# A change to a kernel

A Trainium2 kernel in Tile for eight cores. Each change is traced through the code before it is run; then its result is given, and at the end why.

## The inputs

From the reference program:

~~~python
kernel_name = 'mk_recurrent_d1_jaxref_r8_7c90e2'
~~~

The reference program's inputs, by name, type and shape, before any split over the cores:

~~~text
L0_attn_x: bfloat16 [4, 1024, 256]
L0_attn_q_w: bfloat16 [256, 256]
L0_attn_q_b: bfloat16 [256]
L0_attn_k_w: bfloat16 [256, 256]
L0_attn_k_b: bfloat16 [256]
L0_attn_v_w: bfloat16 [256, 256]
L0_attn_v_b: bfloat16 [256]
L0_attn_o_w: bfloat16 [256, 256]
L0_attn_o_b: bfloat16 [256]
L0_ffn_gate_w: bfloat16 [256, 8]
L0_ffn_fc1_w: bfloat16 [8, 256, 256]
L0_ffn_fc1_b: bfloat16 [8, 256]
L0_ffn_fc2_w: bfloat16 [8, 256, 256]
L0_ffn_fc2_b: bfloat16 [8, 256]
L0_ffn_alpha: bfloat16 [8]
~~~

## The kernel

This version passes the check below.

~~~python
from contextlib import ExitStack
import concourse.bass as bass
from concourse import mybir
F32 = mybir.dt.float32
BF16 = mybir.dt.bfloat16
U32 = mybir.dt.uint32
ACTF = mybir.ActivationFunctionType
ALU = mybir.AluOpType
ENG = mybir.EngineType
AX = mybir.AxisListType
SHIFT = 25.0
HI = 75.0
LO = 68.0
EPS = 1e-5
def input_shard_spec():
    return {"L0_attn_x": (("core_a", "core_b"), None, None)}
def kernel(tc, ins, outs):
    nc = tc.nc
    out = outs[0]
    x = ins["L0_attn_x"]
    with ExitStack() as st:
        st.enter_context(nc.allow_low_precision(reason="bf16 operands, fp32 accumulation"))
        st.enter_context(nc.allow_non_contiguous_dma(reason="small bias loads"))
        sb = st.enter_context(tc.sbuf_pool(name="sb", bufs=1))
        wk = st.enter_context(tc.sbuf_pool(name="wk", bufs=2))
        lnp = st.enter_context(tc.sbuf_pool(name="lnp", bufs=4))
        pb = st.enter_context(tc.sbuf_pool(name="pb", bufs=10))
        big = st.enter_context(tc.psum_pool(name="big", bufs=3))
        sm = st.enter_context(tc.psum_pool(name="sm", bufs=1))
        dram = st.enter_context(tc.tile_pool(name="dr", bufs=1, space=bass.MemoryType.DRAM))
        st.enter_context(tc.manual_schedule(
            engines={ENG.PE, ENG.Activation, ENG.DVE, ENG.Pool, ENG.SP}))
        xr = x[0].rearrange("(j p) d -> p j d", p=128)
        xa = sb.tile([128, 8, 256], BF16, name="xa")
        wnat = {n: sb.tile([128, 2, 256], BF16, name=f"w{n}n") for n in "qkvo"}
        qraw = sb.tile([1, 4, 4, 16], BF16, name="qraw")
        kraw = sb.tile([1, 4, 4, 16], BF16, name="kraw")
        vcol = sb.tile([128, 2], BF16, name="vcol")
        obraw = sb.tile([1, 256], BF16, name="obraw")
        qA = sb.tile([128, 4, 4, 32], BF16, name="qA")
        kA = sb.tile([128, 4, 4, 32], BF16, name="kA")
        qR = sb.tile([128, 128], BF16, name="qR")
        kR = sb.tile([128, 128], BF16, name="kR")
        gwt = sb.tile([128, 2, 8], BF16, name="gwt")
        f1 = sb.tile([128, 8, 2, 256], BF16, name="f1")
        f2 = sb.tile([128, 8, 2, 256], BF16, name="f2")
        fb1 = sb.tile([128, 8, 2], BF16, name="fb1")
        alp = sb.tile([128, 8], BF16, name="alp")
        def load_x(eng, t):
            js = slice(2 * t, 2 * t + 2)
            eng.dma_start(out=xa[:, js, :], in_=xr[:, js, :])
        def load_w(eng, n):
            eng.dma_start(
                out=wnat[n][:],
                in_=ins[f"L0_attn_{n}_w"][:, :].rearrange("(c p) d -> p c d", p=128),
            )
        def load_f(eng, t_, n, e):
            eng.dma_start(
                out=t_[:, e : e + 4],
                in_=ins[f"L0_ffn_{n}_w"][e : e + 4].rearrange("e (c p) i -> p e c i", p=128),
            )
        epst = sb.tile([128, 1], F32, name="epst")
        nc.vector.memset(epst[:], EPS)
        dum = sb.tile([128, 1], F32, name="dum")
        nc.scalar.activation(out=dum[:], in_=epst[:], func=ACTF.Sqrt, bias=epst[:])
        load_x(nc.sync, 0)
        load_w(nc.sync, "q")
        load_x(nc.sync, 1)
        load_w(nc.sync, "k")
        nc.sync.dma_start(
            out=qraw[:], in_=ins["L0_attn_q_b"][:].rearrange("(o t g d) -> o t g d", o=1, t=4, g=4)
        )
        nc.sync.dma_start(
            out=kraw[:], in_=ins["L0_attn_k_b"][:].rearrange("(o t g d) -> o t g d", o=1, t=4, g=4)
        )
        load_x(nc.sync, 2)
        load_x(nc.sync, 3)
        load_w(nc.sync, "v")
        nc.sync.dma_start(
            out=gwt[:], in_=ins["L0_ffn_gate_w"][:, :].rearrange("(c p) e -> p c e", p=128)
        )
        def iota(ap, pat, base=0, cm=0):
            nc.gpsimd.iota(ap, pat, base=base, channel_multiplier=cm,
                           allow_small_or_imprecise_dtypes=True)
        pidx = sb.tile([128, 1], F32, name="pidx")
        idc = sb.tile([128, 128], F32, name="idc")
        jlo = sb.tile([128, 128], F32, name="jlo")
        irow = sb.tile([33, 128], F32, name="irow")
        thr = sb.tile([128, 1], F32, name="thr")
        par = sb.tile([128, 8], F32, name="par")
        hsrc = sb.tile([128, 2], F32, name="hsrc")
        wqT = sb.tile([128, 2, 16, 32], BF16, name="wqT")
        wkT = sb.tile([128, 2, 16, 32], BF16, name="wkT")
        VA = sb.tile([128, 8, 16, 32], BF16, name="VA")
        ones = sb.tile([128, 128], BF16, name="ones")
        cmb = sb.tile([128, 4, 32], BF16, name="cmb")
        cT = sb.tile([128, 4, 128], BF16, name="cT")
        fb2 = sb.tile([128, 256], BF16, name="fb2")
        obr = sb.tile([128, 256], BF16, name="obr")
        ident = sb.tile([128, 128], BF16, name="ident")
        hv = sb.tile([128, 1], F32, name="hv")
        perm = sb.tile([128, 128], BF16, name="perm")
        mA = sb.tile([128, 128], BF16, name="mA")
        eye = sb.tile([128, 2, 128], BF16, name="eye")
        r64 = sb.tile([128, 2], F32, name="r64")
        iota(pidx[:], [[0, 1]], cm=1)
        iota(idc[:], [[1, 128]])
        iota(jlo[:, 0:64], [[2, 64]])
        iota(jlo[:, 64:128], [[2, 64]], base=1)
        nc.gpsimd.memset(wqT[:], 0.0)
        nc.vector.memset(hsrc[:, 0:1], 0.0)
        nc.vector.memset(hsrc[:, 1:2], 1.0)
        warmt = sb.tile([128, 512], BF16, name="warmt")
        nc.vector.memset(warmt[:], 0.0)
        nc.vector.memset(qA[:], 0.0)
        nc.vector.memset(kA[:], 0.0)
        nc.vector.memset(qR[:], 0.0)
        nc.vector.memset(kR[:], 0.0)
        nc.vector.memset(qR[0:1, :], 1.0)
        nc.vector.memset(kR[0:1, :], 1.0)
        nc.vector.memset(qA[0:1, :, :, 0:1], 1.0)
        nc.vector.memset(qA[0:1, :, :, 18:19], 1.0)
        nc.vector.memset(qA[32:33, :, :, 17:18], 1.0)
        nc.vector.memset(kA[0:1, :, :, 17:18], 1.0)
        nc.vector.memset(kA[0:1, :, :, 18:19], -SHIFT)
        nc.vector.memset(kA[32:33, :, :, 0:1], -1.0)
        nc.vector.tensor_scalar(out=ident[:], in0=idc[:], scalar1=pidx[:], scalar2=None,
                                op0=ALU.is_equal)
        iota(irow[:], [[2, 128]])
        nc.gpsimd.memset(wkT[:], 0.0)
        nc.gpsimd.memset(VA[:, :, :, 0:1], 1.0)
        nc.gpsimd.memset(VA[:, :, :, 17:32], 0.0)
        for g in range(4):
            iota(thr[32 * g : 32 * g + 32, :], [[0, 1]], cm=4)
        for g in range(2):
            iota(r64[64 * g : 64 * g + 64, :], [[64, 2]], cm=1)
        iota(par[:], [[1, 8]])
        nc.gpsimd.memset(ones[:], 1.0)
        nc.gpsimd.memset(cmb[:], 0.0)
        nc.gpsimd.memset(cT[:], 0.0)
        nc.gpsimd.memset(fb2[:], 0.0)
        nc.gpsimd.memset(obr[:], 0.0)
        every = sb.tile([128, 4, 8, 256], BF16, name="every")
        cc = st.enter_context(
            tc.collective(replica_groups=[list(range(8))], shared_outs=[every[:]], sems=3)
        )
        pid = nc.partition_id()
        h = pid % 2
        xo = sb.tile([128, 4, 256], BF16, name="xo")
        xor = x[0].rearrange("(t p h) d -> h p t d", t=4, p=128, h=2)
        nc.sync.dma_start(out=xo[:], in_=xor[bass.ds(h, 1)][0])
        load_f(nc.sync, f1, "fc1", 0)
        nc.sync.dma_start(out=vcol[:], in_=ins["L0_attn_v_b"][:].rearrange("(c p) -> p c", p=128))
        nc.sync.dma_start(out=obraw[:], in_=ins["L0_attn_o_b"][:].partition_broadcast(1))
        nc.sync.dma_start(
            out=fb1[:], in_=ins["L0_ffn_fc1_b"][:, :].rearrange("e (c p) -> p e c", p=128)
        )
        load_f(nc.sync, f1, "fc1", 4)
        nc.sync.dma_start(out=alp[:], in_=ins["L0_ffn_alpha"][:].partition_broadcast(128))
        load_w(nc.sync, "o")
        nc.sync.dma_start(out=fb2[0:8, :], in_=ins["L0_ffn_fc2_b"][:, :])
        load_f(nc.sync, f2, "fc2", 0)
        load_f(nc.sync, f2, "fc2", 4)
        def c_perm():
            nc.vector.tensor_copy(out=hv[:], in_=hsrc[:, bass.ds(h, 1)])
            nc.vector.tensor_scalar(out=jlo[:, 0:64], in0=jlo[:, 0:64], scalar1=hv[:],
                                    scalar2=None, op0=ALU.add)
            nc.vector.tensor_scalar(out=jlo[:, 64:128], in0=jlo[:, 64:128], scalar1=hv[:],
                                    scalar2=None, op0=ALU.subtract)
            nc.vector.tensor_scalar(out=perm[:], in0=jlo[:], scalar1=pidx[:], scalar2=None,
                                    op0=ALU.is_equal)
        def c_rows():
            nc.vector.tensor_copy(out=qR[32:33, :], in_=jlo[32:33, :])
            nc.vector.tensor_scalar(out=kR[32:33, :], in0=irow[32:33, :], scalar1=hv[32:33, :],
                                    scalar2=None, op0=ALU.add)
            nc.vector.tensor_copy(out=qA[0:1, :, :, 1:17], in_=qraw[:])
            nc.vector.tensor_scalar(out=kA[0:1, :, :, 1:17], in0=kraw[:], scalar1=0.25,
                                    scalar2=None, op0=ALU.mult)
        def mask_consts():
            for b in range(2):
                nc.vector.tensor_scalar(out=eye[:, b, :], in0=idc[:], scalar1=r64[:, b : b + 1],
                                        scalar2=None, op0=ALU.is_equal)
            th2 = sb.tile([128, 1], F32, name="th2")
            nc.vector.tensor_scalar(out=th2[:], in0=r64[:, 0:1], scalar1=2.0, scalar2=hv[:],
                                    op0=ALU.mult, op1=ALU.add)
            nc.vector.tensor_scalar(out=mA[:], in0=jlo[:], scalar1=th2[:], scalar2=-1.0e30,
                                    op0=ALU.is_gt, op1=ALU.mult)
        sel = sb.tile([128, 2, 32], BF16, name="sel")
        inv = sb.tile([128, 4, 2, 8], F32, name="inv")
        lov = sb.tile([128, 4, 2], F32, name="lov")
        mN = sb.tile([128, 2, 128], BF16, name="mN")
        mpad = sb.tile([128, 4, 4, 32], BF16, name="mpad")
        gm = sb.tile([128, 4, 8], F32, name="gm")
        mx0 = sb.tile([128, 2, 4, 4], F32, name="mx0")
        mx11 = sb.tile([128, 2], F32, name="mx11")
        gsqs = {}
        def guard_memsets():
            nc.gpsimd.memset(sel[:], 0.0)
            for g in range(4):
                nc.gpsimd.memset(sel[32 * g : 32 * g + 32, 0, g : g + 1], 1.0)
            nc.gpsimd.memset(inv[:], 0.0)
            for i in range(2, 8):
                for J in range(i + 1):
                    if (i, J) != (2, 1):
                        lim = HI + SHIFT + max(0, 128 * (i - J) - 127)
                        nc.gpsimd.memset(inv[:, i // 2, i % 2, J : J + 1], 1.0 / (lim * lim))
            nc.gpsimd.memset(lov[:, 0], 0.0)
            nc.gpsimd.memset(lov[:, 1:4], 1.0 / (LO - SHIFT))
            nc.gpsimd.memset(mpad[:], 0.0)
        def guard_consts():
            d1 = sb.tile([128, 2], F32, name="gd1")
            nc.vector.tensor_scalar(out=d1[:, 0:1], in0=thr[:], scalar1=4.0, scalar2=None,
                                    op0=ALU.is_ge)
            nc.vector.tensor_scalar(out=d1[:, 1:2], in0=thr[:], scalar1=64.0, scalar2=d1[:, 0:1],
                                    op0=ALU.is_le, op1=ALU.mult)
            nc.vector.tensor_scalar(out=sel[:, 0], in0=sel[:, 0], scalar1=d1[:, 1:2], scalar2=None,
                                    op0=ALU.mult)
            nc.vector.tensor_scalar(out=sel[:, 1], in0=sel[:, 0], scalar1=-1.0, scalar2=None,
                                    op0=ALU.mult)
        def guard_sq(t):
            gsq = gsqs[t] = sb.tile([128, 4, 512], BF16, name=f"gsq{t}")
            js = slice(2 * t, 2 * t + 2)
            q = QT[:, :, js, :].rearrange("p t j c -> p t (j c)")
            nc.gpsimd.tensor_tensor(out=gsq[:, :, 0:256], in0=q, in1=q, op=ALU.mult)
            e = nc.vector if t == 3 else nc.gpsimd
            e.tensor_tensor(out=gsq[:, :, 256:384], in0=KT[t][:], in1=KT[t][:], op=ALU.mult)
            for j in range(2):
                e.tensor_tensor(
                    out=gsq[:, :, 384 + 64 * j : 448 + 64 * j], in0=QT[:, :, 2 * t + j, 0:64],
                    in1=KT[t][:, :, 64 * j : 64 * j + 64], op=ALU.mult)
        def guard_pe(t):
            tag = "mm" if t % 2 else "oacc"
            gp = sm.tile([128, 4, 128], F32, name=tag, tag=tag)
            for s_, a, b in ((0, 0, 3), (1, 3, 4)):
                for T in range(4):
                    nc.tensor.matmul(
                        out=gp[32 * T : 32 * T + 32, a:b, :], lhsT=sel[:, s_, :],
                        rhs=gsqs[t][:, T, 128 * a : 128 * b], start=s_ == 0, stop=True,
                        tile_position=(0, 32 * T), skip_group_check=True)
            nc.vector.tensor_reduce(out=gm[:, t, :], in_=gp[:].rearrange("p a (b c) -> p (a b) c", b=2), axis=AX.X,
                                    op=ALU.max)
        def guard_flag():
            cs = sb.tile([128, 74], F32, name="cs")
            q2 = sb.tile([128, 4, 2], F32, name="q2")
            c4 = cs[:, 0:64].rearrange("p (t b j) -> p t b j", t=4, b=2)
            bc = [128, 4, 2, 8]
            nc.vector.tensor_reduce(out=q2[:], in_=gm[:, :, 0:4].rearrange("p t (j b) -> p t j b", b=2),
                                    axis=AX.X, op=ALU.max)
            nc.vector.tensor_tensor(out=cs[:, 64:72].rearrange("p (t b) -> p t b", b=2),
                                    in0=gm[:, :, 6:8], in1=lov[:], op=ALU.mult)
            nc.vector.tensor_tensor(
                out=c4, in0=gm[:, :, 4:6].unsqueeze(3).to_broadcast(bc),
                in1=q2[:].rearrange("p t j -> p (t j)").unsqueeze(1).unsqueeze(1).to_broadcast(bc),
                op=ALU.mult)
            nc.vector.tensor_tensor(out=cs[:, 73:74], in0=mx11[:, 0:1], in1=mx11[:, 1:2], op=ALU.max)
            nc.vector.tensor_tensor(out=c4, in0=c4, in1=inv[:], op=ALU.mult)
            nc.vector.tensor_scalar(out=cs[:, 73:74], in0=cs[:, 73:74], scalar1=HI + 128.0,
                                    scalar2=None, op0=ALU.is_gt)
            nc.vector.tensor_reduce(out=cs[:, 72:73], in_=cs[:, 0:72], axis=AX.X, op=ALU.max)
            vio = sb.tile([128, 1], BF16, name="vio")
            nc.vector.tensor_scalar(out=vio[:], in0=cs[:, 72:73], scalar1=1.0,
                                    scalar2=cs[:, 73:74], op0=ALU.is_gt, op1=ALU.add)
            fp = sm.tile([1, 1], F32, name="oacc", tag="oacc")
            nc.tensor.matmul(out=fp[:], lhsT=vio[:], rhs=ones[:, 0:1], start=True, stop=True)
            f = sb.tile([1, 1], U32, name="flag")
            nc.vector.tensor_scalar(out=f[:], in0=fp[:], scalar1=1.0, scalar2=None, op0=ALU.min)
            return f
        def max_half(t, J, gp, mx):
            s_ = big.tile([128, 2, 512], F32, name="big", tag="big")
            for T in range(4):
                for g2 in range(2):
                    g = 2 * gp + g2
                    nc.tensor.matmul(
                        out=s_[:, g2, 128 * T : 128 * T + 128],
                        lhsT=KT[t][32 * g : 32 * g + 32, T, :],
                        rhs=QT[32 * g : 32 * g + 32, T, J, :], start=T == 0,
                        stop=T == 3 and J < 2 * t, tile_position=(32 * g, 0),
                        skip_group_check=True)
            if J >= 2 * t:
                for g2 in range(2):
                    r = slice(64 * g2, 64 * g2 + 64)
                    nc.tensor.matmul(
                        out=s_[:, g2, :].rearrange("p (t c) -> p t c", t=4),
                        lhsT=eye[r, J - 2 * t, :],
                        rhs=mA[r, :].unsqueeze(1).to_broadcast([64, 4, 128]),
                        start=False, stop=True, tile_position=(64 * g2, 0), skip_group_check=True)
            nc.vector.tensor_reduce(
                out=mx[:, J, 2 * gp : 2 * gp + 2, :],
                in_=s_[:].rearrange("p g (t c) -> p g t c", t=4), axis=AX.X, op=ALU.max)
        def pair_max(gp):
            s_ = big.tile([128, 2, 512], F32, name="big", tag="big")
            for T in range(4):
                for g2 in range(2):
                    g = 2 * gp + g2
                    nc.tensor.matmul(
                        out=s_[:, g2, 64 * T : 64 * T + 64],
                        lhsT=QT[32 * g : 32 * g + 32, T, 1, :],
                        rhs=KT[1][32 * g : 32 * g + 32, T, 0:64], start=T == 0, stop=T == 3,
                        tile_position=(32 * g, 0), skip_group_check=True)
            nc.vector.tensor_reduce(out=mx11[:, gp : gp + 1], in_=s_[:, :, 0:256], axis=AX.XY,
                                    op=ALU.max)
        def max_apply(t, mx, kp):
            m = mx[:, 0]
            if t:
                nc.vector.tensor_scalar(out=m, in0=m, scalar1=-256.0 * t, scalar2=None, op0=ALU.add)
            for J in range(1, 2 * t + 2):
                r = slice(64 if J == 2 * t + 1 else 0, 128)
                nc.vector.scalar_tensor_tensor(
                    out=mx[r, 0], in0=mx[r, J], scalar=128.0 * J - 256.0 * t, in1=mx[r, 0],
                    op0=ALU.add, op1=ALU.max)
            nc.vector.tensor_scalar(out=mpad[:, :, :, 18].rearrange("p t g -> p g t"), in0=m,
                                    scalar1=-1.0, scalar2=None, op0=ALU.mult)
            for T in range(4):
                nc.tensor.matmul(out=kp[:, T, :], lhsT=mpad[:, T].rearrange("p g d -> p (g d)"),
                                 rhs=ident[:], start=True, stop=True)
            nc.vector.tensor_tensor(out=KT[t][:], in0=KT[t][:], in1=kp, op=ALU.add)
        def true_max(t):
            nb = 2 * t + 2
            mx = sb.tile([128, nb, 4, 4], F32, name=f"mx{t}")
            for g in range(4):
                for T in range(4):
                    for J in range(0, nb, 4):
                        n = min(4, nb - J)
                        s_ = sm.tile([128, n, 128], F32, name="oacc", tag="oacc")
                        nc.tensor.matmul(
                            out=s_[:], lhsT=KT[t][32 * g : 32 * g + 32, T, :],
                            rhs=QT[32 * g : 32 * g + 32, T, J : J + n, :], start=True, stop=True,
                            tile_position=(32 * g, 0))
                        if J + n == nb:
                            nc.vector.tensor_tensor(out=s_[:, n - 2 : n, :], in0=s_[:, n - 2 : n, :],
                                                    in1=mN[:], op=ALU.add)
                        nc.vector.tensor_reduce(out=mx[:, J : J + n, g, T], in_=s_[:], axis=AX.X,
                                                op=ALU.max)
            kp = sm.tile([128, 4, 128], F32, name="oacc", tag="oacc")
            max_apply(t, mx, kp[:])
        def if_flag(f):
            rv = nc.values_load(f[0:1, 0:1], engines=[ENG.PE, ENG.DVE], min_val=0, max_val=1)
            with tc.If(rv == 1):
                tok = sb.tile([128, 2], F32, name="tok")
                nc.vector.tensor_scalar(out=tok[:, 0:1], in0=pidx[:], scalar1=2.0, scalar2=hv[:],
                                        op0=ALU.mult, op1=ALU.add)
                nc.vector.tensor_scalar(out=tok[:, 1:2], in0=tok[:, 0:1], scalar1=-128.0, scalar2=None,
                                        op0=ALU.add)
                for b in range(2):
                    nc.vector.tensor_scalar(out=mN[:, b, :], in0=jlo[:], scalar1=tok[:, b : b + 1],
                                            scalar2=-1.0e30, op0=ALU.is_gt, op1=ALU.mult)
                for t in (1, 2, 3):
                    true_max(t)
        CQ = sb.tile([128, 4, 128], F32, name="CQ")
        CK = sb.tile([128, 4, 128], F32, name="CK")
        def cq_ck():
            for A, r, C, tag in ((qA, qR, CQ, "mm"), (kA, kR, CK, "oacc")):
                cp = sm.tile([128, 4, 128], F32, name=tag, tag=tag)
                for T in range(4):
                    nc.tensor.matmul(out=cp[:, T, :], lhsT=A[:, T].rearrange("o g d -> o (g d)"),
                                     rhs=r[:], start=True, stop=True)
                nc.scalar.activation(out=C[:], in_=cp[:], func=ACTF.Copy)
        wvT = sb.tile([128, 2, 256], BF16, name="wvT")
        woT = sb.tile([128, 2, 256], BF16, name="woT")
        def wtrans(n):
            tag = "mm" if n in "q" else "oacc"
            ps = sm.tile([128, 2, 256], BF16, name=tag, tag=tag)
            for oc in range(2):
                for kc in range(2):
                    nc.tensor.transpose(
                        out=ps[:, kc, oc * 128 : (oc + 1) * 128],
                        in_=wnat[n][:, oc, kc * 128 : (kc + 1) * 128],
                        identity=ident[:],
                    )
            return ps
        def wev(n, ps):
            if n in "qk":
                nc.scalar.activation(
                    out=(wqT if n == "q" else wkT)[:, :, :, 1:17],
                    in_=ps[:].rearrange("p c (h d) -> p c h d", d=16),
                    func=ACTF.Copy, scale=1.0 if n == "q" else 0.25,
                )
            else:
                if n == "v":
                    nc.scalar.activation(out=wvT[:], in_=ps[:], func=ACTF.Copy)
                else:
                    nc.vector.tensor_copy(out=woT[:], in_=ps[:])
        def fold_bias():
            bp = sm.tile([1, 256], F32, name="mm", tag="mm")
            for kc in range(2):
                nc.tensor.matmul(out=bp[:], lhsT=vcol[:, kc : kc + 1], rhs=woT[:, kc, :],
                                 start=kc == 0, stop=kc == 1)
            nc.vector.tensor_tensor(out=obr[0:1, :], in0=bp[:], in1=obraw[:], op=ALU.add)
        xn = sb.tile([128, 8, 256], BF16, name="xn")
        xnT = sb.tile([128, 2, 8, 128], BF16, name="xnT")
        QT = sb.tile([128, 4, 8, 128], BF16, name="QT")
        KT = [sb.tile([128, 4, 128], BF16, name=f"KT{t}") for t in range(4)]
        lnb = {}
        mvs = sb.tile([128, 8, 2], F32, name="mvs")
        def ln_stats(t):
            st6 = lnp.tile([128, 2, 6], F32, name="st6")
            mv = mvs[:, 2 * t : 2 * t + 2, :]
            rs = lnp.tile([128, 2], F32, name="rs")
            for i in range(2):
                nc.vector.bn_stats(out=st6[:, i, :], in_=xa[:, 2 * t + i, :])
            for i in range(2):
                nc.vector.bn_aggr(out=mv[:, i, :], in_=st6[:, i, :])
            nc.scalar.activation(out=rs[:], in_=mv[:, :, 1], func=ACTF.Sqrt, bias=epst[:])
            lnb[t] = (mv, rs)
        def ln_apply(t):
            mv, rs = lnb[t]
            nc.vector.reciprocal(out=rs[:], in_=rs[:])
            for i in range(2):
                nc.vector.tensor_scalar(
                    out=xn[:, 2 * t + i, :], in0=xa[:, 2 * t + i, :], scalar1=mv[:, i, 0:1],
                    scalar2=rs[:, i : i + 1], op0=ALU.subtract, op1=ALU.mult,
                )
        def trans(t):
            ps = big.tile([128, 2, 2, 128], F32, name="big", tag="big")
            for kc in range(2):
                for i in range(2):
                    nc.tensor.matmul(
                        out=ps[:, kc, i, :], lhsT=xn[:, 2 * t + i, kc * 128 : (kc + 1) * 128],
                        rhs=perm[:], start=True, stop=True,
                    )
            nc.scalar.activation(out=xnT[:, :, 2 * t : 2 * t + 2, :], in_=ps[:], func=ACTF.Copy)
        qps = {}
        kvs = {}
        def q_mm(t):
            qp = qps[t] = big.tile([128, 4, 256], F32, name="big", tag="big")
            for T in range(4):
                for kc in range(2):
                    nc.tensor.matmul(
                        out=qp[:, T, :], lhsT=wqT[:, kc, 4 * T : 4 * T + 4, :],
                        rhs=xnT[:, kc, 2 * t : 2 * t + 2, :], start=kc == 0, stop=kc == 1,
                    )
        def q_ev(t):
            nc.vector.tensor_tensor(
                out=QT[:, :, 2 * t : 2 * t + 2, :],
                in0=qps[t][:].rearrange("p t (j c) -> p t j c", j=2),
                in1=CQ[:].unsqueeze(2).to_broadcast([128, 4, 2, 128]), op=ALU.add)
        def kv_mm(t):
            kt = big.tile([128, 4, 128], F32, name="big", tag="big")
            vt = sm.tile([128, 2, 256], F32, name="oacc", tag="oacc")
            kvs[t] = (kt, vt)
            kp, vp = kt[:], vt[:]
            for T in range(4):
                for kc in range(2):
                    nc.tensor.matmul(
                        out=kp[:, T, :], lhsT=wkT[:, kc, 4 * T : 4 * T + 4, :],
                        rhs=xnT[:, kc, 2 * t : 2 * t + 2, 0:64], start=kc == 0, stop=kc == 1,
                    )
            for i in range(2):
                for kc in range(2):
                    nc.tensor.matmul(
                        out=vp[:, i, :], lhsT=xnT[:, kc, 2 * t + i, :], rhs=wvT[:, kc, :],
                        start=kc == 0, stop=kc == 1,
                    )
        def k_ev(t):
            nc.vector.tensor_tensor(
                out=KT[t][:], in0=kvs[t][0][:],
                in1=CK[:], op=ALU.add)
        def v_ev(t):
            nc.scalar.activation(
                out=VA[:, 2 * t : 2 * t + 2, :, 1:17],
                in_=kvs[t][1][:].rearrange("p j (h d) -> p j h d", d=16), func=ACTF.Copy)
        def warm(n):
            wp = big.tile([128, 2, 512], F32, name="big", tag="big")
            for i in range(n):
                nc.tensor.matmul(out=wp[:, 0, :], lhsT=warmt[:, 0:128], rhs=warmt[:],
                                 start=True, stop=True)
        xoT = sb.tile([128, 2, 512], BF16, name="xoT")
        G = sb.tile([128, 8, 512], BF16, name="G")
        fb1f = sb.tile([128, 8, 2], F32, name="fb1f")
        def router_pe():
            ps = big.tile([128, 2, 512], F32, name="big", tag="big")
            for kc in range(2):
                for J in range(8):
                    nc.tensor.matmul(
                        out=ps[:, kc, 64 * J : 64 * J + 64],
                        lhsT=xa[:, J, kc * 128 : (kc + 1) * 128], rhs=perm[:, 0:64],
                        start=True, stop=True)
            nc.scalar.activation(out=xoT[:], in_=ps[:], func=ACTF.Copy)
        def router_lg():
            lgp = sm.tile([128, 5, 8], F32, name="mm", tag="mm")
            for t in range(4):
                for kc in range(2):
                    nc.tensor.matmul(out=lgp[:, t, :], lhsT=xoT[:, kc, 128 * t : 128 * t + 128],
                                     rhs=gwt[:, kc, :], start=kc == 0, stop=kc == 1)
            for kc in range(2):
                nc.tensor.matmul(out=lgp[:, 4, :], lhsT=ones[:], rhs=gwt[:, kc, :],
                                 start=kc == 0, stop=kc == 1)
            return lgp
        def gelu_table():
            nc.scalar.activation(out=dum[:], in_=epst[:], func=ACTF.Gelu)
        def fb1c():
            nc.vector.tensor_copy(out=fb1f[:], in_=fb1[:])
        def router_stats():
            mh = sb.tile([128, 2, 8, 2], BF16, name="mh")
            nc.vector.tensor_copy(out=mh[:, 0], in_=mvs[:])
            nc.vector.tensor_tensor(out=mh[:, 1], in0=mvs[:], in1=mh[:, 0], op=ALU.subtract)
            sp = sm.tile([128, 4, 2], F32, name="oacc", tag="oacc")
            mhv = mh[:].rearrange("p s (t b) f -> p s b t f", b=2)
            for s_ in range(2):
                for b in range(2):
                    nc.tensor.matmul(
                        out=sp[64 * b : 64 * b + 64], lhsT=perm[:, 0:64], rhs=mhv[:, s_, b],
                        start=s_ == 0, stop=s_ == 1, tile_position=(0, 64 * b),
                        skip_group_check=True)
            mv2 = sb.tile([128, 4, 2], F32, name="mv2")
            rs2 = sb.tile([128, 4], F32, name="rs2")
            nc.vector.tensor_copy(out=mv2[:], in_=sp[:])
            nc.scalar.activation(out=rs2[:], in_=mv2[:, :, 1], func=ACTF.Sqrt, bias=epst[:])
            return mv2, rs2
        def router_dve(lgp, rst):
            mv2, rs2 = rst
            gs = sb.tile([128, 8], F32, name="gs")
            nc.vector.tensor_copy(out=gs[:], in_=lgp[:, 4, :])
            lg = sb.tile([128, 4, 8], F32, name="lg")
            nmg = sb.tile([128, 4, 8], F32, name="nmg")
            bc = [128, 4, 8]
            nc.vector.reciprocal(out=rs2[:], in_=rs2[:])
            nc.vector.tensor_tensor(out=nmg[:], in0=gs[:].unsqueeze(1).to_broadcast(bc),
                                    in1=mv2[:, :, 0:1].to_broadcast(bc), op=ALU.mult)
            nc.vector.tensor_tensor(out=lg[:], in0=lgp[:, 0:4, :], in1=nmg[:], op=ALU.subtract)
            return lg, rs2, bc
        def router_dve1(r):
            lg, rs2, bc = r
            nc.vector.tensor_tensor(out=lg[:], in0=lg[:],
                                    in1=rs2[:].unsqueeze(2).to_broadcast(bc), op=ALU.mult)
            mx = sb.tile([128, 4, 8], F32, name="mx")
            mi = sb.tile([128, 4, 8], U32, name="mi")
            for t in range(4):
                nc.vector.max(out=mx[:, t, :], in_=lg[:, t, :])
            for t in range(4):
                nc.vector.max_index(out=mi[:, t, :], in_max=mx[:, t, :], in_values=lg[:, t, :])
            mif = sb.tile([128, 4, 2], F32, name="mif")
            nc.vector.tensor_copy(out=mif[:], in_=mi[:, :, 0:2])
            dl = sb.tile([128, 4], F32, name="dl")
            ex = sb.tile([128, 4], F32, name="ex")
            w12 = sb.tile([128, 4, 2], F32, name="w12")
            nc.vector.tensor_tensor(out=dl[:], in0=mx[:, :, 1], in1=mx[:, :, 0], op=ALU.subtract)
            oh = sb.tile([128, 4, 2, 8], F32, name="oh")
            bc4 = [128, 4, 2, 8]
            nc.vector.tensor_tensor(
                out=oh[:], in0=par[:].unsqueeze(1).unsqueeze(1).to_broadcast(bc4),
                in1=mif[:].unsqueeze(3).to_broadcast(bc4), op=ALU.is_equal)
            return lg, oh, dl, ex, w12, bc, bc4
        def router_exp(r):
            nc.scalar.activation(out=r[3][:], in_=r[2][:], func=ACTF.Tanh, scale=0.5)
        def router_dve2(r):
            lg, oh, dl, ex, w12, bc, bc4 = r
            for k in range(2):
                nc.vector.tensor_scalar(out=w12[:, :, k], in0=ex[:], scalar1=k - 0.5, scalar2=0.5,
                                        op0=ALU.mult, op1=ALU.add)
            nc.vector.tensor_tensor(out=oh[:], in0=oh[:],
                                    in1=w12[:].unsqueeze(3).to_broadcast(bc4), op=ALU.mult)
            nc.vector.tensor_tensor(out=lg[:], in0=oh[:, :, 0, :], in1=oh[:, :, 1, :], op=ALU.add)
            nc.vector.tensor_tensor(out=cmb[:, :, 0:8], in0=lg[:],
                                    in1=alp[:].unsqueeze(1).to_broadcast(bc), op=ALU.mult)
        def router_out():
            cps = sm.tile([32, 4, 128], BF16, name="mm", tag="mm")
            for t in range(4):
                nc.tensor.transpose(out=cps[:, t, :], in_=cmb[:, t, :], identity=ident[:])
            nc.vector.tensor_copy(out=cT[0:32], in_=cps[:])
            cd = dram.tile([8, 512], BF16, name="cd")
            nc.sync.dma_start(out=cd[:], in_=cT[0:8].rearrange("p t c -> p (t c)"))
            for e in range(0, 8, 4):
                nc.sync.dma_start(out=G[:, e : e + 4], in_=cd[e : e + 4, :].partition_broadcast(128))
        hT = sb.tile([128, 8, 2, 512], BF16, name="hT")
        def ffn1(e):
            hp = big.tile([128, 2, 512], F32, name="big", tag="big")
            for ic in range(2):
                for kc in range(2):
                    nc.tensor.matmul(
                        out=hp[:, ic, :], lhsT=f1[:, e, kc, ic * 128 : (ic + 1) * 128],
                        rhs=xnT[:, kc, :, 0:64], start=kc == 0, stop=kc == 1,
                    )
            for ic in range(2):
                nc.scalar.activation(out=hT[:, e, ic, :], in_=hp[:, ic, :], func=ACTF.Gelu,
                                     bias=fb1f[:, e, ic : ic + 1])
        def hmul(e):
            (nc.gpsimd if e < 3 else nc.vector).tensor_tensor(
                out=hT[:, e], in0=hT[:, e], in1=G[:, e].unsqueeze(1).to_broadcast([128, 2, 512]),
                op=ALU.mult)
        gt = sb.tile([128, 4, 256], F32, name="gt")
        HE = [3, 4, 5, 0, 6, 7, 1, 2]
        def ffn2(a):
            box = {}
            def first(i):
                if i == 0:
                    box["fp"] = sm.tile([128, 2, 256], F32, name="mm", tag="mm")
                nc.tensor.matmul(out=box["fp"][:, i, :], lhsT=cT[:, 2 * a + i, :], rhs=fb2[:],
                                 start=i == 0, stop=False, skip_group_check=True)
            def mid(i, e, ic):
                c = 128 * (2 * a + i)
                nc.tensor.matmul(
                    out=box["fp"][:, i, :], lhsT=hT[:, e, ic, c : c + 128], rhs=f2[:, e, ic, :],
                    start=False, stop=e == HE[-1] and ic == 1, skip_group_check=True)
            def last():
                th = wk.tile([128, 2, 256], F32, name="th")
                nc.scalar.activation(out=th[:], in_=box["fp"][:], func=ACTF.Tanh, scale=0.5)
                nc.vector.scalar_tensor_tensor(out=gt[:, 2 * a : 2 * a + 2, :], in0=th[:],
                                               scalar=1.0, in1=box["fp"][:], op0=ALU.add,
                                               op1=ALU.mult)
            l = [lambda i=i: first(i) for i in range(2)]
            for e in HE:
                for ic in range(2):
                    for i in range(2):
                        l.append(lambda i=i, e=e, ic=ic: mid(i, e, ic))
            l.append(last)
            return l
        oaccs = {}
        Ps = {}
        aTs = {}
        def qk_exp(t, J):
            imm = float(128 * J - 256 * t)
            odd = J == 2 * t + 1
            w = 64 if odd else 128
            lo = 128 - w
            Ps[t, J] = []
            for gp in range(2):
                P = pb.tile([128, 2, 4, 128], BF16, name="P")
                Ps[t, J].append(P)
                s = big.tile([128, 2, 512], F32, name="big", tag="big")
                for T in range(4):
                    for g2 in range(2):
                        g = 2 * gp + g2
                        nc.tensor.matmul(
                            out=s[:, g2, T * w : T * w + w],
                            lhsT=QT[32 * g : 32 * g + 32, T, J, :],
                            rhs=KT[t][32 * g : 32 * g + 32, T, lo:128],
                            start=T == 0, stop=T == 3 and J < 2 * t,
                            tile_position=(32 * g, 0), skip_group_check=True,
                        )
                if J >= 2 * t:
                    for g2 in range(2):
                        r = slice(64 * g2, 64 * g2 + 64)
                        nc.tensor.matmul(
                            out=s[:, g2, 0 : 4 * w].rearrange(
                                "p (t c) -> p t c", t=4)[:, :, 0:64],
                            lhsT=mA[r, :],
                            rhs=eye[r, 0, 0:64].unsqueeze(1).to_broadcast([64, 4, 64]),
                            start=False, stop=True, tile_position=(64 * g2, 0),
                            skip_group_check=True)
                nc.scalar.activation(
                    out=P[:, :, :, lo:128],
                    in_=s[:, :, 0 : 4 * w].rearrange("p g (t c) -> p g t c", t=4),
                    func=ACTF.Exp, bias=imm)
        def pv(t, J):
            if J == 0:
                oaccs[t] = sm.tile([128, 4, 128], F32, name="oacc", tag="oacc")
            P = Ps.pop((t, J))
            lo = 64 if J == 2 * t + 1 else 0
            for T in range(4):
                for g in range(4):
                    nc.tensor.matmul(
                        out=oaccs[t][32 * g : 32 * g + 32, T, lo:128],
                        lhsT=VA[:, J, 4 * T + g, :], rhs=P[g // 2][:, g % 2, T, lo:128],
                        start=J == 0 and T == 0, stop=J == 2 * t + 1,
                        tile_position=(0, 32 * g), skip_group_check=True)
        def pv_rows(t, J):
            if J == 0:
                oaccs[t] = sm.tile([128, 16, 32], F32, name="oacc", tag="oacc")
            P = Ps.pop((t, J))
            lo = 64 if J == 2 * t + 1 else 0
            for g in range(4):
                for T in range(4):
                    nc.tensor.matmul(
                        out=oaccs[t][lo:128, 4 * T + g, 0:17], lhsT=P[g // 2][:, g % 2, T, lo:128],
                        rhs=VA[:, J, 4 * T + g, 0:17], start=J == 0 and g == 0 and T == 0,
                        stop=J == 2 * t + 1, tile_position=(0, lo), skip_group_check=True)
        def norm_rows(t):
            o = oaccs[t]
            rc = wk.tile([128, 16, 1], F32, name="rc")
            nc.vector.reciprocal(out=rc[:], in_=o[:, :, 0:1])
            at = wk.tile([128, 16, 16], BF16, name="at")
            nc.vector.tensor_tensor(out=at[:], in0=o[:, :, 1:17],
                                    in1=rc[:].to_broadcast([128, 16, 16]), op=ALU.mult)
            return at
        def ev_o(t):
            os_ = wk.tile([128, 4, 128], BF16, name="os")
            nc.vector.tensor_copy(out=os_[:], in_=oaccs[t][:])
            return os_
        def norm(os_, tag):
            tp = sm.tile([128, 4, 4, 32], BF16, name=tag, tag=tag)
            for T in range(4):
                nc.tensor.transpose(out=tp[:, T].rearrange("p g d -> p (g d)"), in_=os_[:, T, :],
                                    identity=ident[:])
            rc = wk.tile([128, 4, 4, 1], F32, name="rc")
            nc.vector.reciprocal(out=rc[:], in_=tp[:, :, :, 0:1])
            at = wk.tile([128, 16, 16], BF16, name="at")
            nc.vector.tensor_tensor(out=at[:].rearrange("p (t g) d -> p t g d", t=4),
                                    in0=tp[:, :, :, 1:17],
                                    in1=rc[:].to_broadcast([128, 4, 4, 16]), op=ALU.mult)
            return at
        def trans_o(t, at, tag):
            aps = sm.tile([128, 2, 128], BF16, name=tag, tag=tag)
            atf = at[:].rearrange("p h d -> p (h d)")
            for kc in range(2):
                nc.tensor.transpose(out=aps[:, kc, :], in_=atf[:, kc * 128 : (kc + 1) * 128],
                                    identity=ident[:])
            aTs[t] = sb.tile([128, 2, 128], BF16, name=f"aT{t}")
            nc.vector.tensor_copy(out=aTs[t][:], in_=aps[:])
        def final(t, n, k):
            sp = sm.tile([128, n, 256], F32, name="mm", tag="mm")
            for i in range(n):
                nc.tensor.matmul(out=sp[:, i, :], lhsT=ones[:], rhs=obr[:], start=i == 0,
                                 stop=False, skip_group_check=True)
                for kc in range(2):
                    nc.tensor.matmul(out=sp[:, i, :], lhsT=aTs[t + i][:, kc, :], rhs=woT[:, kc, :],
                                     start=False, stop=kc == 1, skip_group_check=True)
            ts = slice(t, t + n)
            v = wk.tile([128, n, 256], F32, name="v")
            nc.vector.scalar_tensor_tensor(out=v[:], in0=gt[:, ts, :], scalar=0.5, in1=sp[:],
                                           op0=ALU.mult, op1=ALU.mult)
            ot = sb.tile([128, n, 256], BF16, name=f"ot{t}")
            nc.vector.tensor_tensor(out=ot[:], in0=v[:], in1=xo[:, ts, :], op=ALU.add)
            ev = every[:, ts] if n == 1 else every[:, ts].rearrange("p t r d -> p r t d")
            src = ot[:, 0, :] if n == 1 else ot[:]
            inc = 0
            for i in range(n):
                inc += cc.remote_dma_broadcast_einops(
                    every[:, t + i], ot[:, i, :], remote_sem=cc.sems[k],
                    repeat="R p f -> S p R f")
            cc.wait_inc(cc.sems[k], inc, acquire=[every[:, ts]])
            orr = out[:, :, :].rearrange("b (t p h) d -> t p b (h d)", t=4, p=128, h=2)
            for i in range(n):
                nc.sync.dma_start(
                    out=orr[t + i], in_=every[:, t + i].rearrange("p (b h) d -> p b (h d)", h=2))
        guard_memsets()
        warm(5)
        c_perm()
        pq = wtrans("q")
        wev("q", pq)
        ln_stats(0)
        pk = wtrans("k")
        ln_stats(1)
        ln_apply(0)
        c_rows()
        warm(3)
        trans(0)
        wev("k", pk)
        ln_stats(2)
        ln_apply(1)
        warm(4)
        cq_ck()
        q_mm(0)
        trans(1)
        pv_ = wtrans("v")
        ln_apply(2)
        ln_stats(3)
        wev("v", pv_)
        q_ev(0)
        kv_mm(0)
        q_mm(1)
        k_ev(0)
        ln_apply(3)
        trans(2)
        v_ev(0)
        guard_sq(0)
        q_ev(1)
        mask_consts()
        fb1c()
        kv_mm(1)
        k_ev(1)
        v_ev(1)
        guard_sq(1)
        router_pe()
        rst = router_stats()
        guard_consts()
        trans(3)
        gelu_table()
        q_mm(2)
        lgp = router_lg()
        q_ev(2)
        ffn1(0)
        rr = router_dve(lgp, rst)
        rr = router_dve1(rr)
        kv_mm(2)
        v_ev(2)
        router_exp(rr)
        k_ev(2)
        guard_sq(2)
        ffn1(1)
        q_mm(3)
        router_dve2(rr)
        q_ev(3)
        ffn1(2)
        router_out()
        kv_mm(3)
        k_ev(3)
        v_ev(3)
        guard_sq(3)
        ffn1(3)
        pair_max(0)
        guard_pe(0)
        ffn1(4)
        pair_max(1)
        guard_pe(1)
        guard_pe(2)
        ffn1(5)
        guard_pe(3)
        hmul(0)
        ffn1(6)
        fA = guard_flag()
        ffn1(7)
        fa, fb = ffn2(1), ffn2(0)
        def fill(l, n):
            for _ in range(min(n, len(l))):
                l.pop(0)()
        if_flag(fA)
        for e in (1, 2, 3, 4):
            hmul(e)
        po = wtrans("o")
        wev("o", po)
        fold_bias()
        for e in (5, 6, 7):
            hmul(e)
        units = [(t, J) for t in (2, 3, 1, 0) for J in range(2 * t + 2)]
        pieces = [(0, J, gp, mx0) for J in range(2) for gp in range(2)]
        nfill = {0: 6, 1: 7, 2: 7, 3: 3, 4: 7, 5: 5, 7: 3, 8: 7, 9: 3, 10: 7, 11: 7, 12: 8}
        pend = []
        done = {}
        todo = []
        for k, (t, J) in enumerate(units):
            qk_exp(t, J)
            pend.append((t, J))
            fill(fa or fb, nfill.get(k, 0))
            if k >= 13 and todo:
                todo.pop(0)()
            while len(pend) > 1:
                u = pend.pop(0)
                if u[0] == 0:
                    pv_rows(*u)
                else:
                    pv(*u)
                if u[1] == 2 * u[0] + 1:
                    tt = u[0]
                    done[tt] = ev_o(tt)
                    def n_(tt=tt):
                        done[tt] = norm(done[tt], "mm")
                    todo += [n_, lambda tt=tt: trans_o(tt, done[tt], "mm")]
                    if tt == 3:
                        todo.append(lambda: final(2, 2, 0))
                    if tt == 1:
                        todo.append(lambda: final(1, 1, 1))
            if k in (3, 5, 7, 9):
                max_half(*pieces.pop(0))
            if k == 11:
                kp = big.tile([128, 4, 128], F32, name="big", tag="big")
                max_apply(0, mx0, kp[:])
        while todo:
            todo.pop(0)()
        pv_rows(*pend.pop(0))
        at = norm_rows(0)
        trans_o(0, at, "oacc")
        final(0, 1, 2)
~~~

## The check

Each version is built for the chip and then run in the instruction-level simulator with its race detector on. The run must end, and the outputs must be finite and agree with the reference within bounds. A version can fail by a data race, a semaphore race, a deadlock, NaN or inf, wrong values, a read of memory that it has not written, or a refusal by the build. The simulator fills memory that was never written with NaN and refuses most reads of bytes that still belong to an earlier tile. Tile gives a tile its slot at its first write; tiles of one tag take their slots in the order in which the code first writes them, while other ready work may be reordered; a deadlock over slots is found when the kernel is built.

## Change 1, to the kernel above

~~~diff
--- before.py
+++ after.py
@@ -222,14 +222,14 @@
             js = slice(2 * t, 2 * t + 2)
             q = QT[:, :, js, :].rearrange("p t j c -> p t (j c)")
             nc.gpsimd.tensor_tensor(out=gsq[:, :, 0:256], in0=q, in1=q, op=ALU.mult)
-            e = nc.vector if t == 3 else nc.gpsimd
+            e = nc.vector if t >= 2 else nc.gpsimd
             e.tensor_tensor(out=gsq[:, :, 256:384], in0=KT[t][:], in1=KT[t][:], op=ALU.mult)
             for j in range(2):
                 e.tensor_tensor(
                     out=gsq[:, :, 384 + 64 * j : 448 + 64 * j], in0=QT[:, :, 2 * t + j, 0:64],
                     in1=KT[t][:, :, 64 * j : 64 * j + 64], op=ALU.mult)
         def guard_pe(t):
-            tag = "mm" if t % 2 else "oacc"
+            tag = "oacc" if t % 2 else "mm"
             gp = sm.tile([128, 4, 128], F32, name=tag, tag=tag)
             for s_, a, b in ((0, 0, 3), (1, 3, 4)):
                 for T in range(4):
@@ -411,7 +411,8 @@
                     scalar2=rs[:, i : i + 1], op0=ALU.subtract, op1=ALU.mult,
                 )
         def trans(t):
-            ps = big.tile([128, 2, 2, 128], F32, name="big", tag="big")
+            ps = (sm.tile([128, 2, 2, 128], F32, name="mm", tag="mm") if t else
+                  big.tile([128, 2, 2, 128], F32, name="big", tag="big"))
             for kc in range(2):
                 for i in range(2):
                     nc.tensor.matmul(
@@ -434,17 +435,19 @@
                 out=QT[:, :, 2 * t : 2 * t + 2, :],
                 in0=qps[t][:].rearrange("p t (j c) -> p t j c", j=2),
                 in1=CQ[:].unsqueeze(2).to_broadcast([128, 4, 2, 128]), op=ALU.add)
-        def kv_mm(t):
+        def k_mm(t):
             kt = big.tile([128, 4, 128], F32, name="big", tag="big")
-            vt = sm.tile([128, 2, 256], F32, name="oacc", tag="oacc")
-            kvs[t] = (kt, vt)
-            kp, vp = kt[:], vt[:]
+            kvs[t] = [kt]
+            kp = kt[:]
             for T in range(4):
                 for kc in range(2):
                     nc.tensor.matmul(
                         out=kp[:, T, :], lhsT=wkT[:, kc, 4 * T : 4 * T + 4, :],
                         rhs=xnT[:, kc, 2 * t : 2 * t + 2, 0:64], start=kc == 0, stop=kc == 1,
                     )
+        def v_mm(t):
+            vp = sm.tile([128, 2, 256], F32, name="oacc", tag="oacc")
+            kvs[t].append(vp)
             for i in range(2):
                 for kc in range(2):
                     nc.tensor.matmul(
@@ -742,64 +745,68 @@
         cq_ck()
         q_mm(0)
         trans(1)
+        ln_stats(3)
+        ln_apply(2)
+        ln_apply(3)
         pv_ = wtrans("v")
-        ln_apply(2)
-        ln_stats(3)
         wev("v", pv_)
         q_ev(0)
-        kv_mm(0)
+        k_mm(0)
+        trans(2)
         q_mm(1)
+        v_mm(0)
+        trans(3)
+        v_ev(0)
+        rst = router_stats()
+        gelu_table()
         k_ev(0)
-        ln_apply(3)
-        trans(2)
-        v_ev(0)
+        fb1c()
         guard_sq(0)
         q_ev(1)
-        mask_consts()
-        fb1c()
-        kv_mm(1)
+        k_mm(1)
+        router_pe()
         k_ev(1)
+        v_mm(1)
+        ffn1(0)
         v_ev(1)
         guard_sq(1)
-        router_pe()
-        rst = router_stats()
-        guard_consts()
-        trans(3)
-        gelu_table()
         q_mm(2)
         lgp = router_lg()
-        q_ev(2)
-        ffn1(0)
         rr = router_dve(lgp, rst)
         rr = router_dve1(rr)
-        kv_mm(2)
+        ffn1(1)
+        router_exp(rr)
+        q_ev(2)
+        k_mm(2)
+        router_dve2(rr)
+        ffn1(2)
+        k_ev(2)
+        v_mm(2)
         v_ev(2)
-        router_exp(rr)
-        k_ev(2)
         guard_sq(2)
-        ffn1(1)
+        router_out()
         q_mm(3)
-        router_dve2(rr)
+        guard_consts()
+        ffn1(3)
         q_ev(3)
-        ffn1(2)
-        router_out()
-        kv_mm(3)
+        k_mm(3)
         k_ev(3)
+        guard_sq(3)
+        guard_pe(0)
+        v_mm(3)
+        ffn1(4)
         v_ev(3)
-        guard_sq(3)
-        ffn1(3)
         pair_max(0)
-        guard_pe(0)
-        ffn1(4)
+        guard_pe(1)
+        ffn1(5)
         pair_max(1)
-        guard_pe(1)
         guard_pe(2)
-        ffn1(5)
         guard_pe(3)
         hmul(0)
         ffn1(6)
+        ffn1(7)
         fA = guard_flag()
-        ffn1(7)
+        mask_consts()
         fa, fb = ffn2(1), ffn2(0)
         def fill(l, n):
             for _ in range(min(n, len(l))):
~~~

### Trace

1. The hunks in order.
 - `guard_sq`: `t >= 2` moves two kinds of multiply for t=2 from Pool to VectorE. Touches `gsq2`, `KT[2]`, `QT`.
 - `guard_pe`: tag parity is swapped; t=0,2 use "mm" and t=1,3 use "oacc".
 - `trans`: t=1,2,3 take a "mm" tile of [128,2,2,128] F32; t=0 stays in "big".
 - `kv_mm` splits into `k_mm` (big tile, `kvs[t] = [kt]`) and `v_mm` ("oacc" tile, appended).
 - Top level: `ln_stats(3)`, `ln_apply(2)`, `ln_apply(3)`, `trans(2)`, `trans(3)`, `router_stats`, `gelu_table`, `fb1c`, `router_pe` and `ffn1` move earlier; `guard_consts` and `mask_consts` move later; `guard_flag` follows `ffn1(7)`.

2. Names and operands.
 - `k_ev` reads `kvs[t][0][:]` and `v_ev` reads `kvs[t][1][:]`. For every t the order is `k_mm`, then `v_mm`, then `v_ev`, so the append is done before index 1 is used. `k_ev(0)` comes after `v_mm(0)`, and `k_ev(1)` comes before `v_mm(1)`; index 0 exists in both cases.
 - In `v_mm`, `vp` is now the tile rather than its view. The uses are `out=vp[:, i, :]`, which a tile accepts, and `kvs[t][1][:]` matches it.
 - No call to `kv_mm` is left among the printed calls.

3. Space in PSUM. The new "mm" tile in `trans` is 2·2·128·4 = 2048 bytes per partition, exactly one bank. "mm" already holds `cq_ck`'s [128,4,128] F32, also 2048 bytes. Three big slots of two banks plus two single banks make eight, as before. Could the four regions in one bank disturb each other? Each is a single matmul with `start=True, stop=True`. The Trainium skill's PSUM page says `first_mm` clears bits over the bank, not data, so finished regions survive. Closed.

4. Is there a slot cycle on "mm"? All engines run in the written order, so a cycle needs a tile whose last reader is written after the next first write of that tag. The sequence of writers and readers:
 - `wtrans("q")`, read by `wev("q", pq)`.
 - CQ in `cq_ck`, read by its own ACT copy.
 - `trans(1)`, `trans(2)`, `trans(3)`, each read by its own `nc.scalar.activation(out=xnT...)` inside the call.
 - `router_lg`, read by `router_dve` (`gs` and `lg`), which comes before `router_out`.
 - `router_out`, read by the `cT` copy.
 - `guard_pe(0)` and `guard_pe(2)`, each reduced inside the call.
 - then `fold_bias` and `ffn2`, whose first pieces run only in `fill`.
 Nothing on "mm" lies between `router_lg` and `router_dve`. No tile outlives its successor's first write.

5. The same for "oacc".
 - `wtrans("k")`, read by `wev("k", pk)` before `cq_ck`; CK is read by ACT within `cq_ck`.
 - `wtrans("v")` is followed directly by `wev("v", pv_)`.
 - `v_mm(0)` and `v_ev(0)` enclose only `trans(3)`, which uses "mm".
 - `router_stats` takes `sp` after `v_ev(0)` and copies it to `mv2` itself.
 - `v_mm(1)` and `v_ev(1)` enclose `ffn1(0)`, which is big.
 - `v_mm(2)` and `v_ev(2)` are adjacent.
 - `guard_pe(0)` is placed before `v_mm(3)`, but is on "mm" now. Between `v_mm(3)` and `v_ev(3)` there is only `ffn1(4)`.
 - `guard_pe(1)` comes after `v_ev(3)`, then `guard_pe(3)`, then `fp` in `guard_flag`, which is read by the `f` line.
 The parity swap is what keeps `guard_pe(0)` off the bank that the value tiles use. No cycle.

6. "big" has three slots; number its tiles in first-write order.
 - #1 `warm(5)`, #2 `warm(3)`, #3 `trans(0)`, #4 `warm(4)`, #5 `q_mm(0)`, #6 `k_mm(0)`, #7 `q_mm(1)`, #8 `k_mm(1)`, #9 `router_pe`, #10 `ffn1(0)`, #11 `q_mm(2)`, #12 `ffn1(1)`, #13 `k_mm(2)`, #14 `ffn1(2)`, #15 `q_mm(3)`, #16 `ffn1(3)`, #17 `k_mm(3)`, #18 `ffn1(4)`.
 - #8 needs #5 free: `q_ev(0)` is earlier. #9 needs #6: `k_ev(0)` is earlier. For #10, #7 can be free: `q_ev(1)` is earlier. For #11, #8 can be free: `k_ev(1)` is earlier.
 - For #14, #11 can be free: `q_ev(2)` is written before `ffn1(2)`. On DVE it precedes `router_dve2`, so it does not wait for the Tanh.
 - For #16, #13 can be free: `k_ev(2)` is earlier. For #18, #15 can be free: `q_ev(3)` is earlier.
 - #19 `pair_max(0)`, #20 `ffn1(5)`, #21 `pair_max(1)`, #22 `ffn1(6)`, #23 `ffn1(7)`: the reader of the tile three before is earlier in each case (for #20 `k_ev(3)`, for #22 the first `pair_max` reduction).
 No slot is requested ahead of its reader.

7. Are the moved reads ahead of their writers?
 - `router_stats` reads all of `mvs`; `ln_stats(3)` now precedes it, and 0 to 2 ran earlier.
 - `ln_apply(3)` needs `rs` of t=3; its ACT Sqrt sits after `trans(1)`'s copy, whose operands `ln_apply(1)` made earlier. `lnp` has four buffers and four calls, so `rs` is never recycled.
 - `ffn1(0)` reads `xnT[:, kc, :, 0:64]`, hence all four `trans`. `trans(3)` is several calls earlier and `fb1c` precedes it, so `fb1f` is written too.
 - `router_pe` needs `xa` and `perm`, both early. `router_lg` needs `xoT`, `gwt` and `ones`, all written before.
 - `router_dve2` needs `ex` from `router_exp`, which precedes it, and `cmb` reaches `router_out` afterwards.

8. `guard_consts` is later. The first reader of the finished `sel` is `guard_pe(0)`, and `guard_consts()` stands before `ffn1(3)`, well ahead. Its inputs are `thr` and the Pool memsets of `sel`. Closed.

9. `mask_consts` now follows `guard_flag`. Who reads `eye` and `mA`? `max_half` and `qk_exp` do, both in the units loop after `if_flag`. Does anything inside the If read them? `true_max` adds `mN`, which `if_flag` builds from `jlo`, `tok` and `hv`. `pair_max` uses no mask. The masks are therefore written, on DVE before the branch, ahead of every read.

10. `guard_sq(2)`: Pool writes `gsq[:, :, 0:256]` and DVE writes 256:384 and 384:512, disjoint columns. All operands are SBUF bf16 and start at partition 0, so the quadrant warning for two-input Vector instructions does not apply. `q_ev(2)` and `k_ev(2)` precede on DVE. Tile orders `guard_pe(2)`'s PE read after both writers through the tile's access history. `if_flag` may update `KT`, but after these reads in text, so the dependency is kept.

11. Do values change? The arithmetic is the same; the engine change for t=2 repeats a bf16 multiply feeding a threshold. `gelu_table` now runs after the last Sqrt, and the Trainium skill says the compiler back end inserts a load before each activation that needs one. The collective, its semaphores and the output waits are untouched.

12. Weighing. The riskiest new access is `trans(1..3)` and `guard_pe(0)` on the single "mm" bank among moved users. It is closed by each call's own evacuation and by `router_dve` standing before `router_out`. The next risk, `mask_consts` after the flag, is closed by its first readers being in the units loop. No fault was found; the forecast is a pass.

Verdict before the run: it passes the check (chance of passing: 94 in 100).

### Result

The version passed the check.

## Why change 1 passed

A near version deadlocked:

~~~text
concourse.bass_interp.DeadlockException: Deadlock detected!
Tile oacc_449 (needed by I-450, InstMatmult from kernel.py::504) is waiting for a slot of tag 'oacc' (without tag= or offset=, a tile's tag is its name) of pool 'sm' (bufs=1); all of that tag's slots are held by oacc_435.
If the tiles on a line above must be live at the same time, raise bufs= for their tag or give some of them another tag.
Core 0, ins I-451, InstMatmult from kernel.py::504 deadlocked waiting for instruction I-450, InstMatmult from kernel.py::504 to start in instruction I-451
[cut]
~~~

From that version to this one:

~~~diff
--- before.py
+++ after.py
@@ -757,8 +757,8 @@
         v_mm(0)
         trans(3)
+        v_ev(0)
         rst = router_stats()
         gelu_table()
         k_ev(0)
-        v_ev(0)
         fb1c()
         guard_sq(0)
~~~

The narrowest place is the one-slot tag "oacc" around `router_stats`. `v_mm(0)` puts its value tile there, and `router_stats` then takes `sp = sm.tile([128, 4, 2], F32, name="oacc", tag="oacc")`. The slot is free only once `v_ev(0)` has read the value tile. Here `v_ev(0)` stands directly before `rst = router_stats()`, so its ACT copy waits on `v_mm(0)` and on ACT work written earlier, such as the copy in `trans(3)`, none of which needs `sp`.

The near version had `v_ev(0)` after `k_ev(0)`, behind `router_stats`. Then the first matmul into `sp` needs the slot; `v_ev(0)` must release it; on ACT `v_ev(0)` is queued behind the Sqrt that writes `rs2`; that Sqrt reads `mv2`, which is copied from `sp`. The circle is closed.

The message fits: `oacc_449` waits for a slot of 'oacc' (bufs=1) held by `oacc_435`, and I-451 waits for I-450. It names no function, but counting on from the diff's line numbers puts line 504 at the matmul in `router_stats`, so `oacc_449` is `sp`; the tile of that tag written just before it, `oacc_435`, is the one of `v_mm(0)`.

The deciding facts are in the message and the code: the tag has one slot, so the next first write waits for the last reader of the earlier tile, and that reader must not itself wait, through its engine's queue, on the new tile. In the kernel before the change, `v_ev(1)` stood before `router_stats` in the same way.

On a chip. No chip run of this version is shown, and a pass in the simulator leaves that open.

The trace in hindsight. The forecast was right. Step 5 decided it: "`router_stats` takes `sp` after `v_ev(0)`" is the very order that the near version lacks. Step 12 ranked the "mm" bank as the riskiest access, while the near run broke on "oacc". The recounts agree: 2048 bytes for the `trans` tile, eight banks, and 23 tiles of "big" up to `ffn1(7)`. Step 4's "All engines run in the written order" leaned on `manual_schedule`, whose workings are not printed. The pass settles the doubts about slots of "mm", "oacc" and "big" for the build and the simulator.

To carry over. When a change interleaves calls that share a one-slot PSUM tag, check that the evacuation of each tile is written before the next first write of that tag, and that the evacuating engine has nothing queued ahead of it that depends on the new tile.
